# A change to a kernel

A Trainium2 kernel in Tile. Each change is traced through the code before it is run; then its result is given, and at the end why.

## The inputs

From the reference program:

~~~python
kernel_name = 'mk_prb_d2_jaxref_r8_89f004'
~~~

The reference program's inputs, by name, type and shape:

~~~text
L0_attn_x: float32 [2, 1024, 128]
L0_attn_bv_q: float32 [16, 8]
L0_attn_bv_k: float32 [16, 8]
L0_attn_bv_v: float32 [16, 8]
L0_ffn_gw: float32 [128, 32]
L0_ffn_gb: float32 [32]
L0_ffn_w1: float32 [32, 128, 64]
L0_ffn_b1: float32 [32, 64]
L0_ffn_w3: float32 [32, 128, 64]
L0_ffn_b3: float32 [32, 64]
L0_ffn_w2: float32 [32, 64, 128]
L0_ffn_b2: float32 [32, 128]
L0_ffn_sw1: float32 [128, 128]
L0_ffn_sb1: float32 [128]
L0_ffn_sw3: float32 [128, 128]
L0_ffn_sb3: float32 [128]
L0_ffn_sw2: float32 [128, 128]
L0_ffn_sb2: float32 [128]
L1_attn_pos_emb_k: float32 [256, 8]
L1_attn_Wq: float32 [128, 128]
L1_attn_Wk: float32 [128, 128]
L1_attn_Wv: float32 [128, 128]
L1_attn_Wproj: float32 [128, 128]
L1_ffn_gate_w: float32 [16, 128]
L1_ffn_gate_bias: float32 [16]
L1_ffn_gate_proj: float32 [16, 176, 128]
L1_ffn_up_proj: float32 [16, 176, 128]
L1_ffn_down_proj: float32 [16, 128, 176]
L1_ffn_shared_gate_w: float32 [352, 128]
L1_ffn_shared_up_w: float32 [352, 128]
L1_ffn_shared_down_w: float32 [128, 352]
~~~

## The kernel

This version passes the check below. Parts that the changes do not touch are left out, as marked.

~~~python
import math
from contextlib import ExitStack
from functools import partial
import concourse.bass as bass
import concourse.tile as tile
from concourse import mybir
from concourse.masks import make_identity
from concourse._compat import with_exitstack
F32 = mybir.dt.float32
AF = mybir.ActivationFunctionType
ALU = mybir.AluOpType
AX = mybir.AxisListType
PSUM = bass.MemoryType.PSUM
DRAM = bass.MemoryType.DRAM
P = 128
D = 128
B = 2
T = 1024
NT = T // P
TB = 512
NB = T // TB
H = 16
HD = D // H
NS = 4
NG = 4
EPS = 1e-5
BIG = 3.0e38
# ... lines 28 to 32 left out
WX = 4 * I1H + 2 * D
NBLK = (B * T * K1 + E1 * (P - 1)) // P
NTT = B * NT
W = 512
NEAR = 3 * P
RAD = 128
@with_exitstack
def fused_layers_kernel(ctx: ExitStack, tc: tile.TileContext, a: dict, out: bass.AP):
    nc = tc.nc
    const = ctx.enter_context(tc.tile_pool(name="const", bufs=1))
    l1w = ctx.enter_context(tc.tile_pool(name="w1pool", bufs=1, side="right"))
    moe_pool = tc.tile_pool(name="moe", bufs=2, side="right")
    moe = moe_pool.__enter__()
    dram = ctx.enter_context(tc.tile_pool(name="dram", bufs=1, space=DRAM))
    psum = {}
    def psum_pools(n_big, n_acc, n_ffn, n_sm):
        held = ExitStack()
        for name, n in (("big", n_big), ("acc", n_acc), ("ffn", n_ffn), ("sm", n_sm)):
            if n:
                psum[name] = held.enter_context(tc.tile_pool(name=f"ps_{name}{n_sm}", bufs=n, space=PSUM))
        return held
    def big():
        return psum["big"].tile([P, 2, TB], F32, tag="big", name="big")
    def acc():
        return psum["acc"].tile([P, TB], F32, tag="acc", name="acc")
    def small():
        if "sm" not in psum:
            return big()[:, 0, :]
        return psum["sm"].tile([P, TB], F32, tag="sm", name="sm")
    def quads(t):
        return t.rearrange("p (i c) -> p i c", c=P)
    banks = psum_pools(3, 1, 1, 0)
    l0_pool = tc.tile_pool(name="l0", bufs=1)
    l0 = l0_pool.__enter__()
    def load(pool, name, shape, src=None):
        t = pool.tile(shape, F32, tag=name, name=name, bufs=1)
        nc.sync.dma_start(t, a[name] if src is None else src)
        return t
    def load_row(pool, name, n):
        return load(pool, name, [P, n], a[name].partition_broadcast(P))
    xs = [l0.tile([P, NT, D], F32, tag=f"x{b}", name=f"x{b}") for b in range(B)]
# ... lines 74 to 96 left out
    sdw = moe.tile([P, 3, D], F32, tag="sdw", name="sdw", bufs=1)
# ... lines 98 to 103 left out
    pos = const.tile([P, 2 * RAD], F32, tag="pos", name="pos")
    for m in range(H):
        nc.sync.dma_start(pos[m * HD:(m + 1) * HD, :], a["posT"])
    ident = const.tile([P, P], F32, tag="ident", name="ident")
    make_identity(nc, ident)
    mask = const.tile([P, NS], F32, tag="mask", name="mask")
    nc.vector.tensor_reduce(
        mask, ident.rearrange("p (r s d) -> p s r d", r=NG, s=NS), AX.XY, ALU.add
    )
    def sign(src, name):
        pos_ = const.tile([P, 1], F32, tag=name + "p", name=name + "p")
        neg_ = const.tile([P, 1], F32, tag=name + "n", name=name + "n")
        sg = const.tile([P, 1], F32, tag=name + "s", name=name + "s")
        nc.vector.tensor_scalar(pos_, src, 0.0, None, ALU.is_gt)
        nc.vector.tensor_scalar(neg_, src, 0.0, None, ALU.is_lt)
        nc.vector.tensor_sub(sg, pos_, neg_)
        return sg
    sq, sk, sv = sign(bvq, "sq"), sign(bvk, "sk"), sign(bvv, "sv")
    sqk = const.tile([P, 1], F32, tag="sqk", name="sqk")
    nc.vector.tensor_mul(sqk, sq, sk)
    mqk = const.tile([P, NS], F32, tag="mqk", name="mqk")
    nc.vector.tensor_scalar(mqk, mask, sqk, None, ALU.mult)
    msv = const.tile([P, NS], F32, tag="msv", name="msv")
    nc.vector.tensor_scalar(msv, mask, sv, None, ALU.mult)
    posd = const.tile([P, 2 * RAD], F32, tag="posd", name="posd")
    lo_col, hi_col = pos[:, RAD:RAD + 1], pos[:, RAD - 1:RAD]
# ... lines 130 to 132 left out
    is_aux = const.tile([P, NS], F32, tag="is_aux", name="is_aux")
    not_aux = const.tile([P, NS], F32, tag="not_aux", name="not_aux")
    pick = const.tile([P, D], F32, tag="pick", name="pick")
    for s in range(NS):
        rows = ident.rearrange("p (r c) -> p r c", r=NG)[:, :, aux[s]:aux[s] + 1]
        nc.vector.tensor_reduce(is_aux[:, s:s + 1], rows, AX.XY, ALU.add)
        nc.vector.tensor_copy(
            pick.rearrange("p (r s d) -> p r s d", r=NG, s=NS)[:, :, s, :],
            rows.to_broadcast([P, NG, HD]),
        )
    nc.vector.tensor_scalar(not_aux, is_aux, -1.0, 1.0, ALU.mult, ALU.add)
    k_add = const.tile([P, 2, NS], F32, tag="k_add", name="k_add")
    for i, col in enumerate((lo_col, hi_col)):
        nc.vector.tensor_scalar(k_add[:, i, :], not_aux, col, None, ALU.mult)
        nc.vector.tensor_add(k_add[:, i, :], k_add[:, i, :], is_aux)
    rev = const.tile([P, E0], F32, tag="rev", name="rev")
    nc.gpsimd.iota(rev, [[-1, E0]], base=E0, channel_multiplier=0,
                   allow_small_or_imprecise_dtypes=True)
    ahead = l1w.tile([P, P], F32, tag="ahead", name="ahead")
    ones = l1w.tile([P, P], F32, tag="ones", name="ones")
    nc.gpsimd.memset(ones, 1.0)
    nc.gpsimd.affine_select(out=ahead, in_=ones, pattern=[[1, P]], compare_op=ALU.is_ge, fill=0.0,
                            base=-1, channel_multiplier=-1)
    lower = l1w.tile([P, E1, E1], F32, tag="lower", name="lower")
    nc.gpsimd.memset(lower, 1.0)
    nc.gpsimd.affine_select(out=lower, in_=lower, pattern=[[1, E1], [-1, E1]], compare_op=ALU.is_ge,
                            fill=0.0, base=-1, channel_multiplier=0)
    row_no = l1w.tile([P, 1], F32, tag="row_no", name="row_no")
    nc.gpsimd.iota(row_no, [[0, 1]], base=0, channel_multiplier=1, allow_small_or_imprecise_dtypes=True)
    filled = l1w.tile([P, NTT], F32, tag="filled", name="filled")
    nc.gpsimd.iota(filled, [[P, NTT]], base=0, channel_multiplier=0, allow_small_or_imprecise_dtypes=True)
    block_no = l1w.tile([P, NBLK], F32, tag="block_no", name="block_no")
    nc.gpsimd.iota(block_no, [[1, NBLK]], base=0, channel_multiplier=0, allow_small_or_imprecise_dtypes=True)
    zeros = const.tile([P, D], F32, tag="zeros", name="zeros")
    nc.gpsimd.memset(zeros, 0.0)
    def layernorm(x, xn, pool):
        st = pool.tile([P, NT, 6], F32, tag="ln_st", name="ln_st")
        mv = pool.tile([P, NT, 2], F32, tag="ln_mv", name="ln_mv")
# ... lines 171 to 173 left out
        var = pool.tile([P, NT], F32, tag="ln_var", name="ln_var")
        root = pool.tile([P, NT], F32, tag="ln_root", name="ln_root")
        t = pool.tile([P, NT], F32, tag="ln_t", name="ln_t")
        rstd = pool.tile([P, NT], F32, tag="ln_rstd", name="ln_rstd")
# ... lines 178 to 189 left out
    def transpose_tokens(xn, xT):
        for q in range(NB):
            ps = quads(small())
            for i in range(4):
                t = 4 * q + i
                nc.tensor.transpose(ps[:, i, :], xn[:, t * D:(t + 1) * D], ident)
            dst = quads(xT[:, q * TB:(q + 1) * TB])
            if q % 2:
                nc.scalar.copy(dst, ps)
            else:
                nc.vector.tensor_copy(dst, ps)
    def spread(col, n):
        return col.unsqueeze(2).to_broadcast([P, col.shape[1], n])
    def top_k(work, n_rows, n, k, pool, tag, each=None):
        picked = None if each else pool.tile([P, n_rows, n], F32, tag=tag + "p", name=tag + "p")
        best = pool.tile([P, n_rows], F32, tag=tag + "b", name=tag + "b")
        eq = pool.tile([P, n_rows, n], F32, tag=tag + "e", name=tag + "e")
        order = rev[:, E0 - n:E0].unsqueeze(1).to_broadcast([P, n_rows, n])
        for j in range(k):
            yield
            nc.vector.tensor_reduce(best, work, AX.X, ALU.max)
            nc.vector.tensor_tensor(eq, work, spread(best, n), ALU.is_equal)
            nc.vector.tensor_tensor(eq, eq, order, ALU.mult)
            yield
            nc.vector.tensor_reduce(best, eq, AX.X, ALU.max)
            if each:
                one = each[j]
            elif j == 0:
                one = picked
            else:
                one = pool.tile([P, n_rows, n], F32, tag=tag + "o", name=tag + "o")
            nc.vector.tensor_tensor(one, eq, spread(best, n), ALU.is_equal)
            if j and not each:
                nc.vector.tensor_add(picked, picked, one)
            if j < k - 1:
                nc.vector.scalar_tensor_tensor(work, one, -BIG, work, ALU.mult, ALU.add)
        return picked
    def top_groups(sc, n, g, k, pool, tag):
        v = sc.rearrange("p t (g m) -> p (t g) m", g=g)
        names = ["hi", "lo", "hj", "lj"]
        t = {m: pool.tile([P, NT * g], F32, tag=tag + m, name=tag + m) for m in names}
        nc.vector.tensor_tensor(t["hi"], v[:, :, 0], v[:, :, 1], ALU.max)
        nc.vector.tensor_tensor(t["lo"], v[:, :, 0], v[:, :, 1], ALU.min)
        nc.vector.tensor_tensor(t["hj"], v[:, :, 2], v[:, :, 3], ALU.max)
        nc.vector.tensor_tensor(t["lj"], v[:, :, 2], v[:, :, 3], ALU.min)
        yield
        nc.vector.tensor_tensor(t["lo"], t["lo"], t["lj"], ALU.max)
        nc.vector.tensor_tensor(t["lj"], t["hi"], t["hj"], ALU.min)
        nc.vector.tensor_tensor(t["lo"], t["lo"], t["lj"], ALU.max)
        nc.vector.tensor_tensor(t["hi"], t["hi"], t["hj"], ALU.max)
        gs = pool.tile([P, NT, g], F32, tag=tag + "gs", name=tag + "gs")
        nc.vector.tensor_add(gs.rearrange("p t g -> p (t g)"), t["hi"], t["lo"])
        return (yield from top_k(gs, NT, g, k, pool, tag + "k"))
    def gate_logits(xT, w, n):
        ps = small()[:, 0:NT * n].rearrange("p (t n) -> p t n", n=n)
        for i in range(NT):
            nc.tensor.matmul(ps[:, i, :], xT[:, i * P:(i + 1) * P], w, start=True, stop=True)
        return ps
    def combine_weights_out(cw, n, pool, rows, b):
        cwT = pool.tile([n, T], F32, tag="cwT", name="cwT", bufs=2)
        for q in range(NB):
            ps = quads(small())
            for i in range(4):
                nc.tensor.transpose(ps[0:n, i, :], cw[:, 4 * q + i, :], ident)
            nc.vector.tensor_copy(quads(cwT[:, q * TB:(q + 1) * TB]), ps[0:n])
        nc.sync.dma_start(rows[:, b * T:(b + 1) * T], cwT)
        return cwT
    def keep_rows(eng, dst, y, rows, first):
        if first:
            eng.tensor_scalar(dst, y, rows, None, ALU.mult)
        else:
            eng.scalar_tensor_tensor(dst, y, rows, dst, ALU.mult, ALU.add)
    units, opened, closed = [], [], [0]
    later = []
    def ffn_block(parts, xT, tok, yT, bias_mm, out_bias):
        held = {}
        for i, part in enumerate(parts):
            units.append((part, xT, tok, held, i == 0, i == len(parts) - 1, yT, bias_mm, out_bias))
    def open_unit():
        (m, wa, wb, w2m, ba, bb, rows), xT, tok = units[len(opened)][:3]
        if rows is not None:
            cb = moe.tile([P, TB], F32, tag="cb", name="cb", bufs=3)
            for lo, hi, src in rows:
                nc.sync.dma_start(cb[lo:hi, :], src[tok:tok + TB].partition_broadcast(hi - lo))
        hh = big()
        nc.tensor.matmul(hh[0:m, 0, :], wa, xT, start=True, stop=True)
        nc.tensor.matmul(hh[0:m, 1, :], wb, xT, start=True, stop=True)
        sg = moe.tile([P, TB], F32, tag="sg", name="sg")
        t = moe.tile([P, TB], F32, tag="t", name="t")
        h = moe.tile([P, TB], F32, tag="h", name="h", bufs=4)
        if ba is None:
            nc.scalar.activation(sg[0:m], hh[0:m, 0, :], AF.Sigmoid)
            nc.vector.tensor_mul(t[0:m], hh[0:m, 0, :], sg[0:m])
            nc.vector.tensor_mul(h[0:m], hh[0:m, 1, :], t[0:m])
        else:
            nc.scalar.activation(sg[0:m], hh[0:m, 0, :], AF.Sigmoid, bias=ba)
            nc.vector.scalar_tensor_tensor(t[0:m], hh[0:m, 0, :], ba, sg[0:m], ALU.add, ALU.mult)
            nc.vector.scalar_tensor_tensor(h[0:m], hh[0:m, 1, :], bb, t[0:m], ALU.add, ALU.mult)
        if rows is not None:
            nc.gpsimd.tensor_mul(h[0:m], h[0:m], cb[0:m])
        opened.append(h)
    def close_unit():
        (m, _, _, w2m, _, _, _), _, _, held, first, last, yT, bias_mm, out_bias = units[closed[0]]
        h = opened[closed[0]]
        opened[closed[0]] = None
        closed[0] += 1
        if first:
            held["y"] = psum["ffn"].tile([P, TB], F32, tag="ffn", name="ffn")
        y = held["y"]
        nc.tensor.matmul(y, w2m, h[0:m], start=first, stop=last and bias_mm is None)
        if last:
            yT = yT()
            if bias_mm is not None:
                nc.tensor.matmul(y, bias_mm[0], bias_mm[1], start=False, stop=True)
            if out_bias is not None:
                nc.vector.tensor_scalar(yT, y, out_bias, None, ALU.add)
            else:
                nc.scalar.copy(yT, y)
    cw0_rows = dram.tile([E0, B * T], F32, tag="cw0", name="cw0")
    slots_x = dram.tile([NBLK * P, D], F32, tag="slots_x", name="slots_x")
    wx = dram.tile([E1 * P, WX], F32, tag="wx", name="wx")
    slots_y = dram.tile([NBLK * P, D], F32, tag="slots_y", name="slots_y")
    xn0, xT0, cwT0 = {}, {}, {}
    def normed0(b):
        xn0[b] = l0.tile([P, T], F32, tag=f"xn{b}", name=f"xn{b}")
        layernorm(xs[b], xn0[b], l0)
    def turned0(b):
        xT0[b] = l0.tile([P, T], F32, tag=f"xT{b}", name=f"xT{b}")
        transpose_tokens(xn0[b], xT0[b])
    def gate0(b):
        ps = gate_logits(xT0[b], gw, E0)
        sc = l0.tile([P, NT, E0], F32, tag="sc", name="sc")
        red = l0.tile([P, NT], F32, tag="red", name="red")
        work = l0.tile([P, NT, E0], F32, tag="work", name="work")
        nc.vector.tensor_tensor(sc, ps, gb.unsqueeze(1).to_broadcast([P, NT, E0]), ALU.add)
        nc.vector.tensor_reduce(red, sc, AX.X, ALU.max)
        nc.vector.tensor_tensor(sc, sc, spread(red, E0), ALU.subtract)
        nc.scalar.activation(sc, sc, AF.Exp)
        nc.vector.tensor_reduce(red, sc, AX.X, ALU.add)
        nc.vector.reciprocal(red, red)
        nc.vector.tensor_tensor(sc, sc, spread(red, E0), ALU.mult)
        keep = yield from top_groups(sc, E0, G0, KG0, l0, "g0")
        drop = l0.tile([P, NT, G0], F32, tag="drop", name="drop")
        nc.vector.tensor_scalar(drop, keep, -1.0, BIG, ALU.add, ALU.mult)
        wide = [P, NT * G0, E0 // G0]
        kw = keep.rearrange("p t g -> p (t g)").unsqueeze(2).to_broadcast(wide)
        dw = drop.rearrange("p t g -> p (t g)").unsqueeze(2).to_broadcast(wide)
        w4 = work.rearrange("p t (g m) -> p (t g) m", g=G0)
        nc.vector.tensor_tensor(w4, sc.rearrange("p t (g m) -> p (t g) m", g=G0), kw, ALU.mult)
        nc.vector.tensor_tensor(w4, w4, dw, ALU.add)
        picked = yield from top_k(work, NT, E0, K0, l0, "e0")
        nc.vector.tensor_mul(picked, picked, sc)
        yield
        cwT0[b] = combine_weights_out(picked, E0, l0, cw0_rows, b)
    def blocks0(b):
        parts = [
            (P, w1[:, m * P:(m + 1) * P], w3[:, m * P:(m + 1) * P], w2[:, m, :], b1[:, m:m + 1],
             b3[:, m:m + 1], [(0, I0, cw0_rows[2 * m]), (I0, P, cw0_rows[2 * m + 1])])
            for m in range(M0)
        ] + [(P, sw1, sw3, sw2, sb1, sb3, None)]
        def output(q):
            yT0[b, q] = moe.tile([P, TB], F32, tag="yT", name="yT")
            return yT0[b, q]
        for q in range(NB):
            ffn_block(parts, xT0[b][:, q * TB:(q + 1) * TB], b * T + q * TB, partial(output, q),
                      (b2, cwT0[b][:, q * TB:(q + 1) * TB]), sb2)
    attn0, yT0, masked, y_of, at_of = {}, {}, {}, {}, {}
    steps0 = [(b, s, q, kt) for b in range(B) for s in range(NS) for q in range(NB)
              for kt in range(4 * (q + 1))]
    def scores0(i):
        b, s, q, kt = steps0[i]
        if kt == q == 0:
            masked[b, s] = l0.tile([P, T], F32, tag="qm", name="qm", bufs=2)
            nc.vector.tensor_scalar(masked[b, s], xT0[b], mqk[:, s:s + 1], None, ALU.mult)
            if s == 0:
                attn0[b] = l0.tile([P, T], F32, tag="attn", name="attn", bufs=2)
        off = max(0, kt * P - q * TB)
        halves = [big(), big()]
        for r in (2, 3, 0, 1):
            g = slice(32 * r, 32 * r + 32)
            nc.tensor.matmul(
                halves[r // 2][:, r % 2, off:TB], xT0[b][g, kt * P:(kt + 1) * P],
                masked[b, s][g, q * TB + off:(q + 1) * TB], start=True, stop=True,
            )
        at = l0.tile([P, NG, TB], F32, tag="at", name="at", bufs=2)
# ... lines 375 to 385 left out
        b, s, q, kt = steps0[i]
# ... lines 387 to 390 left out
        y, at = y_of[b, s, q], at_of.pop(i)
# ... lines 392 to 399 left out
    def added0(b):
        for q in range(NB):
            nc.gpsimd.tensor_add(yT0[b, q], yT0[b, q], attn0[b][:, q * TB:(q + 1) * TB])
    def merged0(b):
        x2s[b] = const.tile([P, NT, D], F32, tag=f"x2{b}", name=f"x2{b}")
        for q in range(NB):
            ps = quads(small())
            for i in range(4):
                nc.tensor.transpose(ps[:, i, :], yT0[b, q][:, i * P:(i + 1) * P], ident)
            nc.vector.tensor_add(x2s[b][:, 4 * q:4 * q + 4, :], xs[b][:, 4 * q:4 * q + 4, :], ps)
        xn1[b] = const.tile([P, T], F32, tag=f"xn1{b}", name="xn1")
        layernorm(x2s[b], xn1[b], l0)
    def turned1(b):
        xT1[b] = const.tile([P, T], F32, tag=f"xT1{b}", name=f"xT1{b}")
        transpose_tokens(xn1[b], xT1[b])
    chosen = [l1w.tile([P, NTT, E1], F32, tag=f"chosen{j}", name=f"chosen{j}") for j in range(K1)]
    share = l1w.tile([P, NTT, K1], F32, tag="share", name="share")
    def gate1(b):
        ps = gate_logits(xT1[b], gate_w, E1)
        sc = l1w.tile([P, NT, E1], F32, tag="sc", name="sc1")
        sf = l1w.tile([P, NT, E1], F32, tag="sf", name="sf1")
        red = l1w.tile([P, NT], F32, tag="red", name="red1")
# ... lines 422 to 439 left out
    slot_of = l1w.tile([P, NTT, K1], U32, tag="slot_of", name="slot_of")
    weight_row = l1w.tile([P, NBLK], U32, tag="weight_row", name="weight_row")
    def sort1():
        wide = [P, NTT, E1]
        some = l1w.tile(wide, F32, tag="some", name="some")
        at = l1w.tile(wide, F32, tag="at", name="at1")
        count = l1w.tile([P, 4, E1], F32, tag="count", name="count")
        n_tok, n_blk, start_, end_ = (count[:, i, :] for i in range(4))
        slot = l1w.tile([P, NTT, K1], F32, tag="slot", name="slot")
# ... lines 449 to 453 left out
        ps = small()
# ... lines 455 to 482 left out
        row = l1w.tile([P, NBLK], F32, tag="row", name="row")
# ... lines 484 to 493 left out
    def clear(i):
        n = min(4, NBLK - 4 * i)
        nc.sync.dma_start(slots_x[4 * i * P:(4 * i + n) * P, :].rearrange("(i p) d -> p i d", p=P),
                          zeros.unsqueeze(1).to_broadcast([P, n, D]))
    def regroup(i):
        by_row = wx.rearrange("(e p) w -> p e w", p=P)
        if i < 2:
            nc.sync.dma_start(by_row[:, :, i * I1:(i + 1) * I1],
                              a[("gproj", "uproj")[i]].rearrange("p (e w) -> p e w", e=E1))
        else:
            c = slice(2 * I1 + (i - 2) * D, 2 * I1 + (i - 1) * D)
            nc.sync.dma_start(wx.rearrange("(e p) w -> e p w", p=P)[:, 0:I1H, c],
                              a["dproj"].rearrange("(e j p) d -> j e p d", j=2, p=I1H)[i - 2])
            nc.sync.dma_start(by_row[I1H:P, :, c], zeros[I1H:P].unsqueeze(1).to_broadcast([P - I1H, E1, D]))
    scatters, fetched, last_exp = [], {}, {}
    def paced(d):
        tc.add_manual_dep(d.ins, last_exp["name"], mybir.DependencyInfo(
            mybir.DependencyClass.Sync, mybir.DependencyReason.SCHED_ONLY), reason="pace")
    def scatter(i):
        t, j = i // K1, i % K1
        x = xn1[t // NT][:, (t % NT) * D:(t % NT + 1) * D]
        d = nc.gpsimd.indirect_dma_start(
            slots_x[:, :], bass.IndirectOffsetOnAxis(ap=slot_of[:, t, j:j + 1], axis=0), x, None
        )
        tc.declare_no_dep(d.ins, group="scatters", reason="every choice has a slot of its own")
        tc.add_to_no_dep_group("scatters", d.ins)
        scatters.append(d.ins.name)
        paced(d)
    def gather(i):
        t, j = i // K1, i % K1
        y = pools["late"].tile([P, D], F32, tag="got", name="got", bufs=6)
        d = nc.gpsimd.indirect_dma_start(
            y, None, slots_y[:, :], bass.IndirectOffsetOnAxis(ap=slot_of[:, t, j:j + 1], axis=0)
        )
        paced(d)
        fetched[i] = y
    def gathered(i):
        t, j = i // K1, i % K1
        x = x2s[t // NT][:, t % NT, :]
        y = fetched.pop(i)
        nc.gpsimd.tensor_scalar(y, y, share[:, t, j:j + 1], None, ALU.mult)
        nc.gpsimd.tensor_add(x, x, y)
        if t < NT and j == K1 - 1 and t % 4 == 3:
            result(0, t // 4)
    def result(b, q):
        nc.sync.dma_start(out[b, q * TB:(q + 1) * TB, :].rearrange("(i p) d -> p i d", p=P),
                          x2s[b][:, 4 * q:4 * q + 4, :])
    held = {}
    block_w, block_x, block_xT, block_h, block_y = {}, {}, {}, {}, {}
    def fetch_w(i):
        if i >= NBLK:
            return
        if i % 6 < 4:
            t = const.tile([P, T], F32, tag=("xn10", "xn11", "xT10", "xT11")[i % 6], name="blockw")
        else:
            t = held["p"][i % 2][:, 0:T]
        nc.gpsimd.indirect_dma_start(
            t[:, 0:WX], None, wx[:, :], bass.IndirectOffsetOnAxis(ap=weight_row[:, i:i + 1], axis=0)
        )
        block_w[i] = t
    def fetch_x(g):
        if 4 * g >= NBLK:
            return
        n = min(4, NBLK - 4 * g)
        t = quads(held["p"][0][:, T + TB * (g % 2):T + TB * (g % 2 + 1)])
        d = nc.sync.dma_start(
            t[:, 0:n, :], slots_x[4 * g * P:(4 * g + n) * P, :].rearrange("(i p) d -> p i d", p=P)
        )
        for name in scatters:
            tc.add_manual_dep(d.ins, name, mybir.DependencyInfo(
                mybir.DependencyClass.Sync, mybir.DependencyReason.DATA), reason="any slot")
        block_x[g] = t
    def turn_x(g):
        if 4 * g >= NBLK:
            return
        n = min(4, NBLK - 4 * g)
        ps = quads(small())
        x = block_x.pop(g)
        for i in range(n):
            nc.tensor.transpose(ps[:, i, :], x[:, i, :], ident)
        t = quads(held["p"][1][:, T + TB * (g % 2):T + TB * (g % 2 + 1)])
        nc.scalar.copy(t[:, 0:n, :], ps[:, 0:n, :])
        block_xT[g] = t
    def hidden(i):
        w, xT = block_w[i], block_xT[i // 4][:, i % 4, :]
        ps = quads(small())[0:I1H]
        for j in range(4):
            nc.tensor.matmul(ps[:, j, :], w[:, j * I1H:(j + 1) * I1H], xT, start=True, stop=True)
        sg = w[0:I1H, WX:WX + 2 * P].rearrange("p (i c) -> p i c", c=P)
        h = pools["late"].tile([P, 2, P], F32, tag="bh", name="bh", bufs=3)[0:I1H]
        nc.scalar.activation(sg, ps[:, 0:2, :], AF.Sigmoid)
        nc.vector.tensor_mul(sg, ps[:, 0:2, :], sg)
        nc.vector.tensor_mul(h, ps[:, 2:4, :], sg)
        block_h[i] = h
    def outputs(i):
        g, n = i // 4, min(4, NBLK - i // 4 * 4)
        if i % 4 == 0:
            block_y[g] = quads(small())
        ps, h, w = block_y[g], block_h.pop(i), block_w.pop(i)
        for j in range(2):
            c = 4 * I1H + j * D
            nc.tensor.matmul(ps[:, i % 4, :], h[:, j, :], w[0:I1H, c:c + D], start=(j == 0), stop=(j == 1))
        if i % 4 == n - 1:
            t = quads(pools["late"].tile([P, TB], F32, tag="yu", name="by"))
            nc.scalar.copy(t[:, 0:n, :], ps[:, 0:n, :])
            nc.sync.dma_start(
                slots_y[4 * g * P:(4 * g + n) * P, :].rearrange("(i p) d -> p i d", p=P), t[:, 0:n, :]
            )
    def experts():
        held["p"] = [pools["late"].tile([P, NG * TB], F32, tag="p", name="room", bufs=2) for _ in range(2)]
        for i in range(4, 6):
            fetch_w(i)
        for g in range(2):
            fetch_x(g)
        turn_x(0)
        for i in range(NBLK + 2):
            if i < NBLK:
                hidden(i)
            if i >= 2:
                outputs(i - 2)
                fetch_w(i + 4)
            if i % 4 == 1:
                turn_x(i // 4 + 1)
                fetch_x(i // 4 + 2)
    yT1 = {}
    def folded1(b, q):
        ps = quads(small())
        for i in range(4):
            nc.tensor.transpose(ps[:, i, :], yT1[b, q][:, i * P:(i + 1) * P], ident)
        x = x2s[b][:, 4 * q:4 * q + 4, :]
        nc.vector.tensor_add(x, x, ps)
    def blocks1(b):
        parts = []
        for m in range(3):
            n = min(P, SH1 - m * P)
            parts.append((n, sgw[:, m * P:m * P + n], suw[:, m * P:m * P + n], sdw[0:n, m, :], None, None, None))
        def output(q):
            yT1[b, q] = moe.tile([P, TB], F32, tag="yT", name="yT")
            later.append([2, folded1, (b, q)])
            return yT1[b, q]
        for q in range(NB):
            ffn_block(parts, xT1[b][:, q * TB:(q + 1) * TB], b * T + q * TB, partial(output, q), None, None)
    groups = [(b, s, q) for b in range(B) for s in range(NS) for q in range(NB)]
    LEAD = 10
    full, head, near, qa, negmax, yacc, probs = {}, {}, {}, {}, {}, {}, {}
    attn = {}
    pools = {}
    N_BOUNCE = 10
    bounces = []
    def opened1():
        pools["l1"] = ctx.enter_context(tc.tile_pool(name="l1", bufs=1))
        for s in range(NS):
            for i in range(4):
                t = pools["l1"].tile([P, D], F32, tag=f"negmax{s}{i}", name=f"negmax{s}{i}")
                nc.gpsimd.memset(t, 0.0)
                negmax[s, i] = t
    def bounce_rows(i):
        t = dram.tile([NG, P, W], F32, tag=f"bounce{i}", name=f"bounce{i}")
        for r in range(NG):
            nc.sync.dma_start(t[r, :, 0:P - 1], zeros[:, 0:P - 1])
        bounces.append(t)
    def four_banks():
        if "sm" in psum:
            return [small() for _ in range(NG)]
        pairs = [big(), big()]
        return [pairs[r // 2][:, r % 2, :] for r in range(NG)]
    def rows_of(r):
        return slice(32 * r, 32 * r + 32)
    def projections(b):
        l1 = pools["l1"]
        qf = l1.tile([P, T], F32, tag="qf", name="qf")
        kf = l1.tile([P, T], F32, tag="kf", name="kf")
        v = l1.tile([P, NT, D], F32, tag="vf", name="vf")
        for q in range(NB):
            c = slice(q * TB, (q + 1) * TB)
            ps = small()
            nc.tensor.matmul(ps, wq, xT1[b][:, c], start=True, stop=True)
            nc.scalar.mul(qf[:, c], ps, 1.0 / math.sqrt(HD))
            ps = small()
            nc.tensor.matmul(ps, wk, xT1[b][:, c], start=True, stop=True)
            nc.vector.tensor_copy(kf[:, c], ps)
            ps = quads(small())
            for i in range(4):
                t = q * TB + i * P
                nc.tensor.matmul(ps[:, i, :], xT1[b][:, t:t + P], wv, start=True, stop=True)
            nc.scalar.copy(v[:, 4 * q:4 * q + 4, :], ps)
        full[b] = qf, kf, v
    def operands(b, s):
        l1 = pools["l1"]
        qf, kf, v = full[b]
        qs = l1.tile([P, T], F32, tag="qs", name="qs", bufs=2)
        nc.vector.tensor_scalar(qs, qf, mask[:, s:s + 1], None, ALU.mult)
        ks = []
        for i, name in enumerate(("kls", "khs")):
            t = l1.tile([P, T], F32, tag=name, name=name, bufs=2)
            nc.vector.tensor_scalar(t, kf, not_aux[:, s:s + 1], k_add[:, i, s:s + 1], ALU.mult, ALU.add)
            ks.append(t)
        vs = l1.tile([P, NT, D], F32, tag="vs", name="vs", bufs=2)
        nc.gpsimd.tensor_copy(vs, v)
        ones = vs.rearrange("p t (r c) -> p t r c", r=NG)[:, :, :, aux[s]:aux[s] + 1]
        nc.gpsimd.memset(ones, 1.0)
        head[b, s] = qs, ks[0], ks[1], vs
    n_rel = [0]
    def positions(n, pair):
        b, s, q = groups[n]
        l1 = pools["l1"]
        qs = head[b, s][0]
        ps = [t.rearrange("p (j w) -> p j w", j=2) for t in four_banks()]
        for j in range(2):
            t = q * TB + (2 * pair + j) * P
            for r in range(NG):
                g = rows_of(r)
                nc.tensor.matmul(ps[r][:, j, :], qs[g, t:t + P], posd[g, :], start=True, stop=True)
        rel = l1.tile([P, 2 * NG * NEAR], F32, tag="rel", name="rel")
        rel = rel.rearrange("p (j r w) -> p j r w", j=2, r=NG)
        for r in range(NG):
            nc.scalar.copy(rel[:, :, r, 0:2 * RAD], ps[r])
        for j in range(2):
            nc.vector.tensor_copy(
                rel[:, j, :, 2 * RAD:NEAR],
                rel[:, j, :, 2 * RAD - 1:2 * RAD].to_broadcast([P, NG, NEAR - 2 * RAD]),
            )
        for j in range(2):
            bounce = bounces[n_rel[0] % N_BOUNCE]
            n_rel[0] += 1
            nc.sync.dma_start(
                bounce[:, :, P - 1:P - 1 + NEAR].rearrange("r p w -> p r w"), rel[:, j, :, :]
            )
            slot = (4 * n + 2 * pair + j) % 10
            t = pools["l1" if slot < 6 else "late"].tile([P, NG, NEAR], F32, tag=f"near{slot}", name="near")
            skew = bass.AP(bounce.tensor, bounce.offset + P - 1, [[W - 1, P], [P * W, NG], [1, NEAR]])
            nc.sync.dma_start(t, skew)
            near[n, 2 * pair + j] = t
    def spans(lo, hi, cut):
        c = min(max(lo, cut), hi)
        return [(lo, c, 0)] * (lo < c) + [(c, hi, 1)] * (c < hi)
    maxima = {}
    def scan(n, i, half):
        b, s, q = groups[n]
        l1 = pools["l1"]
        qs, kl, kh, _ = head[b, s]
        qt = 4 * q + i
        ps = four_banks()
        lo, hi = 4 * half, 4 * half + 4
        for k0, k1, far in spans(lo, hi, qt + 2):
            for r in range(NG):
                g = rows_of(r)
                nc.tensor.matmul(
                    ps[r][:, (k0 - lo) * P:(k1 - lo) * P], qs[g, qt * P:(qt + 1) * P],
                    (kh if far else kl)[g, k0 * P:k1 * P], start=True, stop=True,
                )
        if half == 0:
            maxima[n, i] = l1.tile([P, NG, 4], F32, tag="maxima", name="maxima", bufs=3), []
        mx, used = maxima[n, i]
        n0, n1 = max(lo, qt - 1), min(hi, qt + 2)
        if n0 >= n1:
            pieces = [(lo, hi, False)]
        else:
            pieces = [(lo, n0, False)] * (lo < n0) + [(n0, n1, True)] + [(n1, hi, False)] * (n1 < hi)
        for k0, k1, close in pieces:
            slot = len(used)
            used.append(slot)
            for r in range(NG):
                part = ps[r][:, (k0 - lo) * P:(k1 - lo) * P]
                if close:
                    junk = l1.tile([P, NEAR], F32, tag="junk", name="junk")
                    w0 = (k0 - (qt - 1)) * P
                    nc.vector.tensor_tensor_reduce(
                        junk[:, 0:(k1 - k0) * P], part, near[n, i][:, r, w0:w0 + (k1 - k0) * P],
                        1.0, -BIG, ALU.add, ALU.max, mx[:, r, slot:slot + 1],
                    )
                else:
                    nc.vector.tensor_reduce(mx[:, r, slot:slot + 1], part, AX.X, ALU.max)
        if half == 1:
            out_ = negmax[s, i].rearrange("p (r c) -> p r c", r=NG)[:, :, aux[s]]
            nc.vector.tensor_reduce(out_, mx[:, :, 0:len(used)], AX.X, ALU.max, negate=True)
    def augment(n):
        b, s, q = groups[n]
        ps = small()
        for i in range(4):
            nc.tensor.matmul(
                ps[:, i * P:(i + 1) * P], negmax[s, i], ident, is_transpose=True, start=True, stop=True
            )
        t = pools["l1"].tile([P, TB], F32, tag="qa", name="qa", bufs=2)
        nc.vector.tensor_add(t, head[b, s][0][:, q * TB:(q + 1) * TB], ps)
        qa[n] = t
    def scores(n, kt):
        b, s, q = groups[n]
        _, kl, kh, _ = head[b, s]
        ps = [small() for _ in range(NG)]
        close = [i for i in range(4) if abs(4 * q + i - kt) <= 1]
        for r in range(NG):
            for i in close:
                w0 = (kt - (4 * q + i) + 1) * P
                nc.tensor.matmul(
                    ps[r][:, i * P:(i + 1) * P], near[n, i][:, r, w0:w0 + P], ident,
                    is_transpose=True, start=(i == close[0]), stop=False, skip_group_check=True,
                )
        cut = min(max(kt - 1 - 4 * q, 0), 4)
        parts = [(0, cut, kh)] * (cut > 0) + [(cut, 4, kl)] * (cut < 4)
        for m, (i0, i1, k) in enumerate(parts):
            for r in range(NG):
                g = rows_of(r)
                nc.tensor.matmul(
                    ps[r][:, i0 * P:i1 * P], k[g, kt * P:(kt + 1) * P], qa[n][g, i0 * P:i1 * P],
                    start=(m == 0 and not close), stop=(m == len(parts) - 1), skip_group_check=True,
                )
        p = pools["late"].tile([P, NG * TB], F32, tag="p", name="p", bufs=2)
        p = p.rearrange("p (r c) -> p r c", r=NG)
        for r in range(NG):
            e = nc.scalar.activation(p[:, r, :], ps[r], AF.Exp)
        last_exp["name"] = e.ins.name
        probs[n, kt] = p
    def values(n, kt, part):
        b, s, q = groups[n]
        vs = head[b, s][3]
        if kt == 0:
            yacc[n] = acc()
        y = yacc[n]
        for r in range(NG):
            nc.tensor.matmul(
                y[rows_of(r), part], vs[:, kt, rows_of(r)], probs[n, kt][:, r, part],
                start=(kt == 0), stop=(kt == NT - 1 and part.stop == TB),
            )
    def unload(n):
        b, s, q = groups[n]
        late = pools["late"]
        if s == q == 0:
            attn[b] = [late.tile([P, T], F32, tag=name, name=name) for name in ("attn1", "sums")]
        yu = late.tile([P, TB], F32, tag="yu", name="yu")
        nc.scalar.copy(yu, yacc[n])
        for dst, rows in zip(attn[b], (mask, is_aux)):
            keep_rows(nc.vector, dst[:, q * TB:(q + 1) * TB], yu, rows[:, s:s + 1], s == 0)
    def finish(b, q):
        y, sums = attn[b]
        for i in range(4):
            c = slice(q * TB + i * P, q * TB + (i + 1) * P)
            ps = small()
            nc.tensor.matmul(ps[:, 0:P], pick, sums[:, c], start=True, stop=True)
            inv = pools["late"].tile([P, P], F32, tag="inv", name="inv", bufs=2)
            nc.vector.reciprocal(inv, ps[:, 0:P])
            nc.vector.tensor_mul(y[:, c], y[:, c], inv)
    def project(b, q):
        y = attn[b][0]
        ps = quads(small())
        for i in range(4):
            c = slice(q * TB + i * P, q * TB + (i + 1) * P)
            nc.tensor.matmul(ps[:, i, :], y[:, c], wp, start=True, stop=True)
        x = x2s[b][:, 4 * q:4 * q + 4, :]
        nc.vector.tensor_add(x, x, ps)
        if b:
            result(b, q)
    begin = {}
    def at_step(t, f, *args):
        begin.setdefault(t, []).append((f, args))
    for n, (b, s, q) in enumerate(groups):
        t0 = 8 * n - LEAD
        if q == 0:
            if s == 0:
                at_step(t0 - 8, projections, b)
            at_step(t0 - 7, operands, b, s)
        for pair in range(2):
            at_step(0 if (n, pair) == (1, 1) else 8 * n - 13 + 4 * pair, positions, n, pair)
    for n, (b, s, q) in enumerate(groups):
        for m in range(8):
            if 8 * n - LEAD + m < 0:
                at_step(8 * n - LEAD + m, scan, n, m // 2, m % 2)
    at_step(-2, augment, 0)
    gates = {}
    def begin_gate(key, gen):
        gates[key] = gen
        next(gen)
    def go_on(key, last=False):
        for _ in gates[key]:
            if not last:
                return
    N_ATT, U0, HALF = len(steps0), 13, NB * (M0 + 1)
    N_PARTS0, N_PARTS1 = 15, 12
    extra = {}
    def at(c, f, *args):
        extra.setdefault(c, []).append((f, args))
    at(0, normed0, 0)
    at(0, turned0, 0)
# ... lines 877 to 887 left out
    at(26, blocks0, 1)
    m0 = U0 + HALF + 3
    at(m0, added0, 0)
    at(m0 + 1, merged0, 0)
    at(m0 + 5, turned1, 0)
    at(m0 + 6, begin_gate, (1, 0), gate1(0))
    for i in range(N_PARTS1):
        at(m0 + 7 + i, go_on, (1, 0))
    at(m0 + 9 + N_PARTS1, go_on, (1, 0), True)
    for i in range(N_BOUNCE):
        at(30 + i, bounce_rows, i)
    for i in range(-(-NBLK // 4)):
        at(30 + N_BOUNCE + i, clear, i)
    for i in range(4):
        at(60 + 4 * i, regroup, i)
    at(N_ATT, blocks1, 0)
    at(N_ATT + 2, added0, 1)
    at(N_ATT + 4, merged0, 1)
    at(N_ATT + 5, lambda: l0_pool.__exit__(None, None, None))
    at(N_ATT + 5, opened1)
    at(N_ATT + 9, turned1, 1)
    at(N_ATT + 9, blocks1, 1)
    LAST = N_ATT + 22
    for t in sorted(begin):
        if t < 0:
            for f, args in begin[t]:
                at(LAST + t * (LAST - N_ATT - 6) // -min(begin), f, *args)
    with tc.manual_schedule(engines={mybir.EngineType.PE}):
        c = 0
        while c < LAST or closed[0] < len(units):
            for f, args in extra.get(c, ()):
                f(*args)
            if c < N_ATT:
                scores0(c)
                due = max(0, c - U0 + 1)
                if due > HALF:
                    due = HALF + (due - HALF) * HALF // (N_ATT - U0 - HALF)
            else:
                due = len(units)
            fresh = len(opened) < due
            if fresh:
                open_unit()
            if 0 < c <= N_ATT:
                values0(c - 1)
            if closed[0] < len(opened) - 2 or (not fresh and c >= N_ATT and closed[0] < len(opened)):
                close_unit()
            for entry in list(later):
# ... lines 935 to 938 left out
            c += 1
        for _, f, args in later:
            f(*args)
    moe_pool.__exit__(None, None, None)
    banks.close()
    banks = psum_pools(0, 1, 0, 7)
    ctx.callback(banks.close)
    pools["late"] = ctx.enter_context(tc.tile_pool(name="late", bufs=1, side="right"))
    N_STEPS = 8 * len(groups)
    left, right, whole = slice(0, TB // 2), slice(TB // 2, TB), slice(0, TB)
    def is_near(t):
        if t >= N_STEPS:
            return False
        q = groups[t // 8][2]
        return any(abs(4 * q + i - t % 8) <= 1 for i in range(4))
    SORT, SCATTER, EXPERTS = 1, 26, 8 * len(groups) // B
    aside = {}
    def beside(t, f, *args):
        aside.setdefault(t, []).append((f, args))
    def routing():
        yield from gate1(1)
        yield from sort1()
    route = routing()
    def route_on(last=False):
        for _ in route:
            if not last:
                return
    for t in range(SORT, SCATTER - 1):
        for i in range(1 + t % 2):
            beside(t, route_on)
    beside(SCATTER - 1, route_on, True)
    for i in range(NTT * K1):
        beside(SCATTER + i // 2, scatter, i)
        beside(EXPERTS + 1 + 3 * i // 4, gather, i)
        beside(EXPERTS + 4 + 3 * i // 4, gathered, i)
    for i in range(4):
        beside(EXPERTS - 1, fetch_w, i)
    with tc.manual_schedule(engines={mybir.EngineType.PE}):
        for t in range(N_STEPS + 1):
            if t == EXPERTS:
                values(t // 8 - 1, NT - 1, whole)
                experts()
            before = begin.get(t, ())
            for f, args in before:
                if f is not positions:
                    f(*args)
            if t < N_STEPS:
                scores(t // 8, t % 8)
            n, kt = (t - 1) // 8, (t - 1) % 8
            halved = 0 < kt and t + 1 < N_STEPS and not is_near(t + 1) and not before
            if t and t != EXPERTS:
                values(n, kt, left if halved else whole)
            m = t + LEAD
            if m < N_STEPS:
                scan(m // 8, m % 8 // 2, m % 2)
            if halved:
                values(n, kt, right)
            for f, args in before:
                if f is positions:
                    f(*args)
            if (t + 2) % 8 == 0 and t + 2 < N_STEPS:
                augment((t + 2) // 8)
            for f, args in aside.get(t, ()):
                f(*args)
            n, k = (t - 9) // 8, (t - 9) % 8
            if t >= 9 and k == 0:
                unload(n)
            b, s, q = groups[min(max(n, 0), len(groups) - 1)]
            if t >= 9 and s == NS - 1 and n < len(groups):
                if k == 2:
                    finish(b, q)
                if k == 4:
                    project(b, q)
        unload(len(groups) - 1)
        finish(*groups[-1][::2])
        project(*groups[-1][::2])
def kernel(**inputs):
    import numpy as np
# ... lines 1017 to 1053 left out
    nc = bacc.Bacc("TRN2", target_bir_lowering=False, num_devices=1)
    arrays, args = {}, {}
    for name, v in laid.items():
        v = np.ascontiguousarray(v)
        arrays[f"in_{name}_dram"] = v
        args[name] = nc.dram_tensor(
            f"in_{name}_dram", v.shape, mybir.dt.from_np(v.dtype), kind="ExternalInput"
        ).ap()
    out = nc.dram_tensor("out_0_dram", (B, T, D), F32, kind="ExternalOutput").ap()
    with tile.TileContext(nc) as tc:
        fused_layers_kernel(tc, args, out)
    r = run_bass_kernel_spmd(nc, [arrays], core_ids=[0])
    return r.results[0]["out_0_dram"]
~~~

## The check

Each version is built for the chip and then run in the instruction-level simulator with its race detector on. The run must end, and the outputs must be finite and agree with the reference within bounds. A version can fail by a data race, a semaphore race, a deadlock, NaN or inf, wrong values, a read of memory that it has not written, or a refusal by the build. The simulator fills memory that was never written with NaN and refuses most reads of bytes that still belong to an earlier tile. Tile gives a tile its slot at its first write; tiles of one tag take their slots in the order in which the code first writes them, while other ready work may be reordered; a deadlock over slots is found when the kernel is built.

## Change 1, to the kernel above

~~~diff
--- before.py
+++ after.py
@@ -62,6 +62,7 @@
     def quads(t):
         return t.rearrange("p (i c) -> p i c", c=P)
     banks = psum_pools(3, 1, 1, 0)
+    early = ctx.enter_context(tc.tile_pool(name="early", bufs=1))
     l0_pool = tc.tile_pool(name="l0", bufs=1)
     l0 = l0_pool.__enter__()
     def load(pool, name, shape, src=None):
@@ -279,8 +280,9 @@
         h = moe.tile([P, TB], F32, tag="h", name="h", bufs=4)
         if ba is None:
             nc.scalar.activation(sg[0:m], hh[0:m, 0, :], AF.Sigmoid)
-            nc.vector.tensor_mul(t[0:m], hh[0:m, 0, :], sg[0:m])
-            nc.vector.tensor_mul(h[0:m], hh[0:m, 1, :], t[0:m])
+            nc.scalar.copy(t[0:m], hh[0:m, 1, :])
+            nc.vector.tensor_mul(sg[0:m], hh[0:m, 0, :], sg[0:m])
+            nc.gpsimd.tensor_mul(h[0:m], t[0:m], sg[0:m])
         else:
             nc.scalar.activation(sg[0:m], hh[0:m, 0, :], AF.Sigmoid, bias=ba)
             nc.vector.scalar_tensor_tensor(t[0:m], hh[0:m, 0, :], ba, sg[0:m], ALU.add, ALU.mult)
@@ -660,10 +662,9 @@
     def rows_of(r):
         return slice(32 * r, 32 * r + 32)
     def projections(b):
-        l1 = pools["l1"]
-        qf = l1.tile([P, T], F32, tag="qf", name="qf")
-        kf = l1.tile([P, T], F32, tag="kf", name="kf")
-        v = l1.tile([P, NT, D], F32, tag="vf", name="vf")
+        qf = early.tile([P, T], F32, tag="qf", name="qf")
+        kf = early.tile([P, T], F32, tag="kf", name="kf")
+        v = early.tile([P, NT, D], F32, tag="vf", name="vf")
         for q in range(NB):
             c = slice(q * TB, (q + 1) * TB)
             ps = small()
@@ -671,32 +672,33 @@
             nc.scalar.mul(qf[:, c], ps, 1.0 / math.sqrt(HD))
             ps = small()
             nc.tensor.matmul(ps, wk, xT1[b][:, c], start=True, stop=True)
-            nc.vector.tensor_copy(kf[:, c], ps)
+            nc.scalar.copy(kf[:, c], ps)
             ps = quads(small())
             for i in range(4):
                 t = q * TB + i * P
                 nc.tensor.matmul(ps[:, i, :], xT1[b][:, t:t + P], wv, start=True, stop=True)
             nc.scalar.copy(v[:, 4 * q:4 * q + 4, :], ps)
         full[b] = qf, kf, v
+    def queries(b, s):
+        qs = early.tile([P, T], F32, tag="qs", name="qs", bufs=2)
+        nc.vector.tensor_scalar(qs, full[b][0], mask[:, s:s + 1], None, ALU.mult)
+        head[b, s] = (qs,)
     def operands(b, s):
         l1 = pools["l1"]
-        qf, kf, v = full[b]
-        qs = l1.tile([P, T], F32, tag="qs", name="qs", bufs=2)
-        nc.vector.tensor_scalar(qs, qf, mask[:, s:s + 1], None, ALU.mult)
+        _, kf, v = full[b]
         ks = []
         for i, name in enumerate(("kls", "khs")):
             t = l1.tile([P, T], F32, tag=name, name=name, bufs=2)
-            nc.vector.tensor_scalar(t, kf, not_aux[:, s:s + 1], k_add[:, i, s:s + 1], ALU.mult, ALU.add)
+            nc.gpsimd.tensor_scalar(t, kf, not_aux[:, s:s + 1], k_add[:, i, s:s + 1], ALU.mult, ALU.add)
             ks.append(t)
         vs = l1.tile([P, NT, D], F32, tag="vs", name="vs", bufs=2)
         nc.gpsimd.tensor_copy(vs, v)
         ones = vs.rearrange("p t (r c) -> p t r c", r=NG)[:, :, :, aux[s]:aux[s] + 1]
         nc.gpsimd.memset(ones, 1.0)
-        head[b, s] = qs, ks[0], ks[1], vs
-    n_rel = [0]
-    def positions(n, pair):
+        head[b, s] += (*ks, vs)
+    n_rel, bounce_of = [0], {}
+    def by_position(n, pair):
         b, s, q = groups[n]
-        l1 = pools["l1"]
         qs = head[b, s][0]
         ps = [t.rearrange("p (j w) -> p j w", j=2) for t in four_banks()]
         for j in range(2):
@@ -704,7 +706,7 @@
             for r in range(NG):
                 g = rows_of(r)
                 nc.tensor.matmul(ps[r][:, j, :], qs[g, t:t + P], posd[g, :], start=True, stop=True)
-        rel = l1.tile([P, 2 * NG * NEAR], F32, tag="rel", name="rel")
+        rel = early.tile([P, 2 * NG * NEAR], F32, tag="rel", name="rel")
         rel = rel.rearrange("p (j r w) -> p j r w", j=2, r=NG)
         for r in range(NG):
             nc.scalar.copy(rel[:, :, r, 0:2 * RAD], ps[r])
@@ -714,16 +716,22 @@
                 rel[:, j, :, 2 * RAD - 1:2 * RAD].to_broadcast([P, NG, NEAR - 2 * RAD]),
             )
         for j in range(2):
-            bounce = bounces[n_rel[0] % N_BOUNCE]
+            bounce = bounce_of[n, pair, j] = bounces[n_rel[0] % N_BOUNCE]
             n_rel[0] += 1
             nc.sync.dma_start(
                 bounce[:, :, P - 1:P - 1 + NEAR].rearrange("r p w -> p r w"), rel[:, j, :, :]
             )
+    def near_by(n, pair):
+        for j in range(2):
+            bounce = bounce_of.pop((n, pair, j))
             slot = (4 * n + 2 * pair + j) % 10
             t = pools["l1" if slot < 6 else "late"].tile([P, NG, NEAR], F32, tag=f"near{slot}", name="near")
             skew = bass.AP(bounce.tensor, bounce.offset + P - 1, [[W - 1, P], [P * W, NG], [1, NEAR]])
             nc.sync.dma_start(t, skew)
             near[n, 2 * pair + j] = t
+    def positions(n, pair):
+        by_position(n, pair)
+        near_by(n, pair)
     def spans(lo, hi, cut):
         c = min(max(lo, cut), hi)
         return [(lo, c, 0)] * (lo < c) + [(c, hi, 1)] * (c < hi)
@@ -851,14 +859,10 @@
         if q == 0:
             if s == 0:
                 at_step(t0 - 8, projections, b)
+            at_step(t0 - 7, queries, b, s)
             at_step(t0 - 7, operands, b, s)
         for pair in range(2):
-            at_step(0 if (n, pair) == (1, 1) else 8 * n - 13 + 4 * pair, positions, n, pair)
-    for n, (b, s, q) in enumerate(groups):
-        for m in range(8):
-            if 8 * n - LEAD + m < 0:
-                at_step(8 * n - LEAD + m, scan, n, m // 2, m % 2)
-    at_step(-2, augment, 0)
+            at_step(8 * n - 13 + 4 * pair, positions, n, pair)
     gates = {}
     def begin_gate(key, gen):
         gates[key] = gen
@@ -901,17 +905,28 @@
     for i in range(4):
         at(60 + 4 * i, regroup, i)
     at(N_ATT, blocks1, 0)
+    at(N_ATT, projections, 0)
+    at(N_ATT, queries, 0, 0)
+    at(N_ATT + 1, by_position, 0, 0)
     at(N_ATT + 2, added0, 1)
+    at(N_ATT + 2, by_position, 0, 1)
     at(N_ATT + 4, merged0, 1)
     at(N_ATT + 5, lambda: l0_pool.__exit__(None, None, None))
     at(N_ATT + 5, opened1)
-    at(N_ATT + 9, turned1, 1)
+    for pair in range(2):
+        at(N_ATT + 5, near_by, 0, pair)
+    at(N_ATT + 5, operands, 0, 0)
+    at(N_ATT + 5, by_position, 1, 0)
+    at(N_ATT + 6, near_by, 1, 0)
+    at(N_ATT + 8, turned1, 1)
     at(N_ATT + 9, blocks1, 1)
-    LAST = N_ATT + 22
-    for t in sorted(begin):
-        if t < 0:
-            for f, args in begin[t]:
-                at(LAST + t * (LAST - N_ATT - 6) // -min(begin), f, *args)
+    for m in range(LEAD):
+        at(N_ATT + 7 + m, scan, m // 8, m % 8 // 2, m % 2)
+    at(N_ATT + 9, by_position, 1, 1)
+    at(N_ATT + 12, queries, 0, 1)
+    at(N_ATT + 12, operands, 0, 1)
+    LAST = N_ATT + 7 + LEAD
+    at(LAST - 1, augment, 0)
     with tc.manual_schedule(engines={mybir.EngineType.PE}):
         c = 0
         while c < LAST or closed[0] < len(units):
@@ -923,7 +938,8 @@
                 if due > HALF:
                     due = HALF + (due - HALF) * HALF // (N_ATT - U0 - HALF)
             else:
-                due = len(units)
+                due = 2 * HALF + (min(max(c - N_ATT - 1, 0), 2) if c < N_ATT + 7 else c - N_ATT - 4)
+            due = min(due, len(units))
             fresh = len(opened) < due
             if fresh:
                 open_unit()
@@ -951,7 +967,7 @@
             return False
         q = groups[t // 8][2]
         return any(abs(4 * q + i - t % 8) <= 1 for i in range(4))
-    SORT, SCATTER, EXPERTS = 1, 26, 8 * len(groups) // B
+    SORT, SCATTER, EXPERTS = 1, 31, 8 * len(groups) // B
     aside = {}
     def beside(t, f, *args):
         aside.setdefault(t, []).append((f, args))
@@ -964,7 +980,7 @@
             if not last:
                 return
     for t in range(SORT, SCATTER - 1):
-        for i in range(1 + t % 2):
+        for i in range(1 + (t % 4 == 0)):
             beside(t, route_on)
     beside(SCATTER - 1, route_on, True)
     for i in range(NTT * K1):
@@ -974,9 +990,10 @@
     for i in range(4):
         beside(EXPERTS - 1, fetch_w, i)
     with tc.manual_schedule(engines={mybir.EngineType.PE}):
+        near_by(1, 1)
         for t in range(N_STEPS + 1):
             if t == EXPERTS:
-                values(t // 8 - 1, NT - 1, whole)
+                values((t - 1) // 8, (t - 1) % 8, whole)
                 experts()
             before = begin.get(t, ())
             for f, args in before:
@@ -985,7 +1002,7 @@
             if t < N_STEPS:
                 scores(t // 8, t % 8)
             n, kt = (t - 1) // 8, (t - 1) % 8
-            halved = 0 < kt and t + 1 < N_STEPS and not is_near(t + 1) and not before
+            halved = 0 < kt and t != EXPERTS and t + 1 < N_STEPS and not is_near(t + 1) and not before
             if t and t != EXPERTS:
                 values(n, kt, left if halved else whole)
             m = t + LEAD
~~~

### Trace

1. The hunks, in the diff's order.
- New SBUF pool `early` (bufs=1), opened before `l0`.
- `open_unit`, `ba is None` branch: ScalarE copies `hh[:,1]` to `t`, VectorE multiplies into `sg` in place, GpSimd writes `h`.
- `projections`: tags `qf`, `kf`, `vf` move to `early`; the `kf` copy moves to ScalarE.
- `queries` splits off (`qs`, `early`, bufs=2); `kls`/`khs` are written by GpSimd.
- `positions` splits into `by_position` (`rel` in `early`, bounce write) and `near_by` (skew read, `near{slot}`).
- `begin`: `queries` added, negative-step scans and `augment` removed.
- New `at` schedule from `N_ATT`; new `LAST`.
- New `due`, clamped to `len(units)`.
- `SCATTER` 26 to 31; `route_on` pacing.
- `near_by(1, 1)` before the second loop; `values` index; `halved`.

2. Constants. `steps0` has 2·4·(4+8) = 96 entries, so `N_ATT` = 96 and `LAST` = 113. `groups` has 16 entries, group 0 = (0,0,0), group 1 = (0,0,1); `EXPERTS` = 64. M0, E0, K1 and the weight loads are in left-out lines.

3. Operand legality. `nc.gpsimd.tensor_mul(h, t, sg)` has three SBUF operands. `nc.gpsimd.tensor_scalar(t, kf, not_aux, k_add)` has SBUF tiles and two fp32 scalars. The Trainium skill, "PSUM — Partial Sum Buffer", bars GpSimd from PSUM and allows VectorE one PSUM input; `tensor_mul(sg, hh[:,0], sg)` has one. The product is still a·sigmoid(a)·b. ScalarE and VectorE both read bank 0 of `hh`, and the multiply needs `sg`, which orders them.

4. Pool nesting and space. On the left side `early` lies under `l0`; `l0` exits at c=101, and `l1` opens over `early`. `early` holds 4+4+4+8+12 = 32 KiB. After c=101 the total is unchanged, as these tags left `l1`. Before it the peak grows by 32 KiB: printed `l0` tags are about 64 KiB plus small gate tiles, `const` about 28, `moe` about 28, giving roughly 152 of 208 KiB before the `l1w` tiles and the unseen weights. The total cannot be formed; the printed part leaves a wide margin.

5. Units. Does `yT0[1,1]` exist before `added0(1)` at c=98? At c=95 `due` = HALF + (83−HALF)·HALF//(83−HALF) = 2·HALF, with closes two behind. At c=96 and 97 `due` = 2·HALF, `fresh` is false, and one unit closes each step. Both `yT0[1,q]` exist by c=97.
Layer-1 units: u0 opens at 98, u1 at 99; they close at 100 and 101; c=102 does nothing; u2 opens at 103 (`due` +3), u3 at 104, u4 at 105, when u2 closes and takes a `yT` slot. `merged0(1)` read both `yT` slots at c=100, so its transposes come earlier in the PE order and no slot cycle forms. At most three `h` are live against bufs=4. `blocks1(1)` at 105 follows `turned1(1)` at 104, which follows `xn1[1]` from c=100.

6. Writers before readers. `projections(0)` at 96 reads `xT1[0]`, written at `m0+5`, as `blocks1(0)` at 96 also requires. `queries(0,0)` follows in the same step. `by_position` runs at 97, 98, 101, 105 on `head[0,0][0]`, with bounces 0–1, 2–3, 4–5, 6–7, whose left columns were zeroed at c=30..39. `near_by(0,·)` at 101 is registered after `opened1` and takes `near0..3`; `near_by(1,0)` at 102 takes `near4,5`; `near_by(1,1)` takes `near6,7` from `late`, opened just before. The skew read reaches column 127−p+w, from 0 to 510, all written. The first scan at 103 finds `operands(0,0)` from 101.

7. Second loop. Steps for n=0, n=1 and `operands(0,1)` (8·2−17 = −1) are negative and never run there; c=108 supplies `queries(0,1)` and `operands(0,1)`. `positions(2,0)` at t=3 takes bounces 8–9 and `near8,9`; `positions(2,1)` at t=7 takes bounces 0–1, read back at c=101. `queries(0,2)` at t=15 needs the slot of `qs(0,0)`, last read by `augment(1)` at t=6. At t=64, `values(7, 7, whole)` equals the old index, and `is_near(65)` already made `halved` false.

8. Routing. `route_on` runs 29+7 = 36 times, as before (24+12), then drains at t=30. Scatters end at 31 + (16·K1−1)//2 and must precede `fetch_w` at t=63, which reuses `xn10`/`xn11`. The passing bound 26+8·K1−1 ≤ 63 gives K1 ≤ 4; with K1 = 4 the new end is t=62, one step inside.

9. Scans against `augment(0)`. Scan m runs at c = 103+m: m=8 is `scan(1,0,0)` at 111, m=9 is `scan(1,0,1)` at 112. `at(LAST - 1, augment, 0)` is also c=112 and is registered after the scans. Does the scan overwrite what `augment` reads? With `half == 1` it writes `negmax[s, i]` with s=0, i=0, the tile that `scan(0,0,1)` filled at c=104. In the passing code `augment` stood at −2 and this scan at −1. Now `augment(0)` reads `negmax[0,0]` after group 1 has written it. Tile orders this as write then read, so it is not a race. Query tile 0 of group 0 receives the maxima of query tile 4. Tiles 1–3 are unaffected.

10. Effect of the wrong shift. `qa` = `qs` + transposed `negmax`; `k_add` puts 1 in the aux rows of both `kl` and `kh`, so every score of a query gets the same shift. `vs` has ones in the aux column, so `sums` adds up the same `p` that weights the values, and `finish` divides by it. A common factor exp(m − m′) cancels in fp32. The fault shows only if two tokens' maxima for one head differ by about 87 or more, where `Exp` overflows or every term underflows, and NaN or inf follows. The operands come from a layernorm, with `1/sqrt(HD)` on q. The scale of `wq`, `wk` and `posT` is not printed.

11. Weighing. No certain fault appears in ordering, slots or operand rules. Step 9 is a real defect that occurs on every schedule, for 128 tokens and four heads, but step 10 shows it cancels unless scores span tens of units; then it would surface as NaN or inf. A refusal for space during the `l0` phase would come first in time but is only possible. The riskiest new access is `augment(0)` reading `negmax[0,0]`, closed by `nc.vector.tensor_mul(y[:, c], y[:, c], inv)`. The forecast is a pass, with modest confidence.

Verdict before the run: it passes the check (chance of passing: 56 in 100).

### Result

The version produced NaN or inf.

~~~text
NonfiniteError: dt.float32@sm_3720_set:[[512, 128], [1, 512]]_acted has 8 nonfinite elements, 0.01220703125%
~~~

## Trying a fix

Step 9 found it: at c=112 `augment(0)` follows `scan(1,0,1)`. The message fits the `Exp` in `scores`: 128 by 512 is one `sm` bank; 8 of 65536 is 0.01220703125%. A wrong shift likely overflowed there. The repair must put `augment(0)` between scans 7 and 9.

~~~diff
--- before.py
+++ after.py
@@ -927,5 +927,5 @@
     at(N_ATT + 12, operands, 0, 1)
     LAST = N_ATT + 7 + LEAD
-    at(LAST - 1, augment, 0)
+    at(LAST - 2, augment, 0)
     with tc.manual_schedule(engines={mybir.EngineType.PE}):
         c = 0
~~~

With LAST = 113, `augment(0)` runs at c=111, after `scan(0,3,1)` at 110 and `scan(1,0,0)`, which writes no `negmax`. `scan(1,0,1)` at 112 then waits for its read, so each query gets its own maxima. No space is added; one `big` allocation moves one step earlier. The remaining risk is a later fault, in the routing or at the expert step, which the early stop may have hidden. Chance of passing: 88 in 100.

The patched version passed the check.

The run confirms that putting `augment(0)` ahead of `scan(1, 0, 1)` removes the non-finite values; the patched version was not run on a chip. The patch cures the fault. It gives up only the one-step-later place of `augment(0)` and keeps all other hunks. No later fault of the kind the forecast feared appeared, though the single run proves no hunk on its own.

## Why change 1 failed

The rule comes from the code: `negmax[s, i]` is keyed without `q`, so `augment(n)` must read it before the next group with the same `s` rewrites it. Before the change, registration from `begin` in sorted step order kept that read first. Tile then preserved the order written. The program fixes the wrong order too, so a chip gets the same wrong shift, and fp32 cannot hold those weights (not run on a chip).

The trace in hindsight. Step 9 found the cause. Steps 10 and 11 then discounted it. Step 11's "No certain fault appears in ordering, slots or operand rules" is false: the read after the overwrite in step 9 is a certain fault of program order.

Step 11 calls the read "closed by `nc.vector.tensor_mul(y[:, c], y[:, c], inv)`". That line closes nothing once `Exp` has returned inf, because the activation comes before the division. The pass rested on a spread of scores that no printed line bounds; step 10 itself admits that the scale of `wq`, `wk` and `posT` is not printed.

The printed code pointed the other way. `scan` makes a full extra pass for each row's maximum, and it is that maximum which bounds the argument of `Exp`. A defect certain on every schedule, with NaN or inf named as its symptom, supported a forecast of NaN or inf.

To carry over. When a schedule change moves the reader of a buffer shared by several groups, list every write to that buffer that now comes before the read in program order, in the same step or in an earlier one, and check that the last of them belongs to the reader's own group. A wrong softmax shift counts as a fault unless printed lines bound the argument of `Exp`, since the later division cannot undo an overflow.
